# A change to a kernel

A Trainium2 kernel in raw Bass. Each change is traced through the code before it is run; then its result is given, and at the end why.

## The inputs

The reference program's inputs, by name, type and shape:

~~~text
x: float32 [2, 512, 512]
ctx_512: float32 [2, 1024, 128]
g_xattn: float32 [1]
g_ffn: float32 [1]
L0_xattn_Wq: float32 [2048, 512]
L0_xattn_w_kc_q: float32 [16, 128, 384]
L0_xattn_w_kc_kv: float32 [16, 128, 128]
L0_xattn_W_qr: float32 [16, 384, 64]
L0_xattn_W_kr: float32 [16, 128, 64]
L0_xattn_Wo: float32 [512, 2048]
L0_ffn_w1: float32 [2048, 512]
L0_ffn_g1: float32 [512]
L0_ffn_w2: float32 [2048, 512]
L0_ffn_g2: float32 [512]
L0_ffn_w3: float32 [512, 2048]
L0_ffn_g3: float32 [2048]
~~~

## The kernel

This version passes the check below. Parts that the changes do not touch are left out, as marked.

~~~python
from contextlib import ExitStack
import numpy as np
import concourse.bass as bass
from concourse import mybir
ALU = mybir.AluOpType
ACT = mybir.ActivationFunctionType
F32 = mybir.dt.float32
F32R = mybir.dt.float32r
BF16 = mybir.dt.bfloat16
FP8 = mybir.dt.float8e4
I32 = mybir.dt.int32
I16 = mybir.dt.int16
AX_X = mybir.AxisListType.X
P = 128
BATCH, SEQ, DIM = 2, 512, 512
LCTX, DC = 1024, 128
HEADS, HK, DCQ, R = 16, 128, 384, 64
FF = 2048
TOK = BATCH * SEQ
TT = TOK // P
ST = SEQ // P
LT = LCTX // P
DT = DIM // P
QT = DCQ // P
PAIRS = HEADS // 2
UNITS = 2 * HEADS
NF = 512
WPARTS = 4
WHALF = FF // 2
LN_EPS = 1e-05
RMS_EPS = 1e-08
# ... lines 32 to 45 left out
SUM_HALVES, QUANT_HALVES, SUM_PAIRS = 6, 8, 4
# ... lines 47 to 55 left out
        before = task[:2] == ("out", 3)
# ... lines 57 to 80 left out
BANKS = 3
# ... lines 82 to 93 left out
PLACE = {v: {u: PLACE0[v] + i for i, u in enumerate(us)} for v, us in USERS.items()}
# ... lines 95 to 97 left out
def bank_before(variant, user):
    at = PLACE[variant][user] - BANKS
# ... lines 100 to 108 left out
def build(nc, A):
    with ExitStack() as ctx:
        def sb(name, shape, dt=F32):
            return ctx.enter_context(nc.sbuf_tensor(name, shape, dt))
        def pst(name, shape, dt=F32):
            return ctx.enter_context(nc.psum_tensor(name, shape, dt))
        def sem(name):
            return ctx.enter_context(nc.semaphore(name))
        ident = sb("ident", [P, P])
        x_sb = sb("x_sb", [P, TT, DIM])
        small = sb("small", [P, 256])
        wq8 = sb("wq8", [P, 3 * WPARTS, FF], FP8)
        E = sb("E", [P, 2, ST, LCTX])
# ... lines 122 to 135 left out
        minus_half = small[:, 176:184]
# ... lines 137 to 139 left out
        ln2_rstd = small[:, 208:216]
        ln2_nbias = small[:, 216:224]
        ln2_eps = small[:, 224:232]
        ln_nbias = small[:, 248:256]
        ln2_mv = small[:, 232:248].rearrange("p (t c) -> p t c", c=2)
        att = ExitStack()
        def sa(name, shape, dt=F32):
            return att.enter_context(nc.sbuf_tensor(name, shape, dt))
# ... lines 148 to 178 stand in the diff
        qn12 = sb("qn12", [P, 2, 2, DIM], I16)
        q12T = sb("q12T", [P, 2, 2, DT, P], BF16)
# ... lines 181 to 190 stand in the diff
        y_rms = fs[:, 8:16]
        y_am = fs[:, 28:32]
        y_fac = fs[:, 32:36]
        y_deq = fs[:, 36:40]
        h_ms = fs[:, 40:42]
        h_rms = fs[:, 42:44]
        h_am4 = fs[:, 44:52]
# ... lines 198 to 200 left out
        g3 = E[:, 0, 0:2, :].rearrange("p a b -> p (a b)")
        ps_s = pst("ps_s", [P, 2, LCTX])
        ps_ctx = pst("ps_ctx", [P, NF])
        ps_b = pst("ps_b", [P, 3, NF])
        ps_et, ps_side = ps_b[:, 0:2, :], ps_b[:, 2, :]
        ps_s4 = ps_s[:, :, :].rearrange("p a (b c) -> p (a b) c", c=NF)
        halves = E[:, :, :, :].rearrange("p h a b -> p h (a b)")
        xn = halves[:, :, 2 * LCTX:].rearrange("p h (t d) -> p h t d", d=DIM)
        kv_raw = halves[:, :, 0:LCTX].rearrange("p h (l d) -> p h l d", d=DC)
        rot = halves[:, :, LCTX:2 * LCTX].rearrange("p h (l d) -> p h l d", d=DC)
        trig = w_stage[:, 0, 0:LT * DC].rearrange("p (c l d) -> p c l d", c=2, d=DC // 2)
        ld_x, ld_ctx = ([sem(n + str(b)) for b in range(BATCH)] for n in ("ld_x", "ld_ctx"))
        ld_const, ld_gate = sem("ld_const"), sem("ld_gate")
        ld_qw, ld_kr, ld_bw, ld_g = (sem(n) for n in ("ld_qw", "ld_kr", "ld_bw", "ld_g"))
        ld_w = [sem("ld_w0"), sem("ld_w1")]
        dve_pro, pow_done, xn_ready, xnt_psum, xnt_copied = (
            sem(n) for n in ("dve_pro", "pow_done", "xn_ready", "xnt_psum", "xnt_copied"))
        kv_ready = [sem("kv0_ready"), sem("kv1_ready")]
        ln_var, ln_bias, rope_pool, kvlo_ready = (sem(n) for n in ("ln_var", "ln_bias", "rope_pool", "kvlo_ready"))
        kvhi_ready, kvt_psum, kvthi_ready, kvt_ready = (
            sem(n) for n in ("kvhi_ready", "kvt_psum", "kvthi_ready", "kvt_ready"))
        gate_ready, mz_zeroed = sem("gate_ready"), sem("mz_zeroed")
        side_done, side_hi, side_freed = sem("side_done"), sem("side_hi"), sem("side_freed")
        wkhi_ready, wk_ready = sem("wkhi_ready"), sem("wk_ready")
        scores_done, max_done, exp_done, inv_done, scaled = (
            sem(n) for n in ("scores_done", "max_done", "exp_done", "inv_done", "scaled"))
        et_done, ethi_done, et_split, pv_done, ctxhi_done, ctx_done = (
            sem(n) for n in ("et_done", "ethi_done", "et_split", "pv_done", "ctxhi_done", "ctx_done"))
        pool_passed, pe_passed, dve_passed, act_passed = (sem(n) for n in ("pool_passed", "pe_passed", "dve_passed", "act_passed"))
        w_taken, w_total, mean_chain, w_tanh_ready, w_tern_ready = (
            sem(n) for n in ("w_taken", "w_total", "mean_chain", "w_tanh_ready", "w_tern_ready"))
# ... lines 232 to 252 left out
        def next_unit(p, w):
            return unit_ahead(p, w, 1)
        y_ready, yg_ready, yam_ready, yms_ready, yrms_ready, yfac_chain, q12_ready, ydeq_ready = (
            sem(n) for n in ("y_ready", "yg_ready", "yam_ready", "yms_ready", "yrms_ready",
                             "yfac_chain", "q12_ready", "ydeq_ready"))
        t12_done, q12T_ready, gate_done, up_done, sil_done, h_done, hg_done, ham_ready = (
            sem(n) for n in ("t12_done", "q12T_ready", "gate_done", "up_done", "sil_done", "h_done", "hg_done",
                             "ham_ready"))
        hms_ready, hms_scaled, hrms_ready, hfac_chain, q3_ready, t3_done, et_free = (
            sem(n) for n in ("hms_ready", "hms_scaled", "hrms_ready", "hfac_chain", "q3_ready",
                             "t3_done", "et_free"))
        hdeq_ready = sem("hdeq_ready")
        mm3_done, side_read, stored, ffn_chain, atanh_dve, atanh_act, ln2_var, ln2_done, ln2_bias = (
            sem(n) for n in ("mm3_done", "side_read", "stored", "ffn_chain", "atanh_dve", "atanh_act", "ln2_var",
                             "ln2_done", "ln2_bias"))
# ... lines 268 to 279 stand in the diff
                    step(2 * j + k, k, mm=True, norm=True, turn=True, quant=True, out=True)
            step(6, 0, mm=True, turn=True, quant=True, out=True)
# ... lines 282 to 294 stand in the diff
            sp.dma_start(g3, A["g3"].partition_broadcast(P)).then_inc(ld_g, 16)
            with sp.Fori(0, TT) as t:
# ... lines 297 to 375 stand in the diff
                            pe.wait_ge(q3_ready, t - 1)
                        pe.wait_ge(et_free, 2 * t + (a - 5 + ET_FREE0))
                        for b in range(8):
                            last = nc.tensor.transpose(t3[:, a, b, :], qn3[:, k, (8 * a + b) * P:(8 * a + b + 1) * P].bitcast(BF16), identb[:, :])
                        last.then_inc(t3_done, 1)
                if out:
                    pe.wait_ge(et_free, 2 * t + (ET_FREE0 - 2))
                    pe.wait_ge(side_read, t + (SIDE_READ0 - 2))
                    pe.sem_inc(pe_passed, 1)
                    for f in range(FF // P):
                        last = nc.tensor.matmul(ps_side, q3T[:, k, f, :], wq8[:, 2 * DT + f // 4, (f % 4) * NF:(f % 4 + 1) * NF],
                                                start=(f == 0), stop=(f == FF // P - 1))
                    last.then_inc(mm3_done, 1)
            ffn_steps(step, pe.Fori)
        def atanh_act_part(act, i):
            if i == 0:
                act.wait_ge(atanh_dve, 4)
                nc.scalar.activation(f_scr[:, 3:6], f_scr[:, 0:3], ACT.Ln).then_inc(atanh_act, 1)
            else:
                act.wait_ge(atanh_dve, 5)
                nc.scalar.activation(f_scr[:, 6:9], f_atanh, ACT.Tanh).then_inc(atanh_act, 1)
        def norm_act(act, t, k):
            if isinstance(t, int) and t in (-2, 0):
                act.wait_ge(ln2_bias, 1 if t < 0 else 2)
            if not (isinstance(t, int) and t < 0):
# ... lines 401 to 415 stand in the diff
                if norm:
# ... lines 417 to 430 stand in the diff
                        copy_act(q3T[:, k, 8 * a:8 * a + 8, :].rearrange("p c s -> p (c s)"), t3[:, a, :]).then_inc(et_free, 1)
                if quant:
                    if not (isinstance(t, int) and t < 3):
                        act.wait_ge(t3_done, 2 * t - 4)
# ... lines 435 to 446 stand in the diff
            chain_count[0] += 1
            ins.then_inc(ffn_chain, 1)
            dve.wait_ge(ffn_chain, chain_count[0])
        def ln2_stats(dve, i):
            tiles = range(TT)[LN2_GROUPS[i]]
            if i < 2:
                dve.wait_ge(side_freed, side_index(7, "last", ("out", i, 1)) + 1)
            else:
                dve.wait_ge(side_read, SIDE_READ0)
            for t in tiles:
                last = nc.vector.bn_stats(ln_st[:, t, :], x_sb[:, t, :])
            link(dve, last)
            for t in tiles:
                last = nc.vector.bn_aggr(ln2_mv[:, t, :], ln_st[:, t, :])
            link(dve, last)
            cols = LN2_GROUPS[i]
            nc.vector.tensor_scalar(ln2_eps[:, cols], ln2_mv[:, cols, 1], LN_EPS, None, ALU.add).then_inc(ln2_var, 1)
        def ln2_negbias(dve, i):
            cols = LN2_GROUPS[i]
            dve.wait_ge(ln2_done, i + 1)
            nc.vector.scalar_tensor_tensor(ln2_nbias[:, cols], ln2_mv[:, cols, 0], -1.0, ln2_rstd[:, cols], ALU.mult, ALU.mult)\
                .then_inc(ln2_bias, 1)
            link(dve, nc.vector.tensor_tensor(y_ms[:, cols], ln2_rstd[:, cols], ln2_rstd[:, cols], ALU.mult))
            link(dve, nc.vector.tensor_tensor(y_ms[:, cols], y_ms[:, cols], ln2_mv[:, cols, 1], ALU.mult))
            nc.vector.tensor_scalar(y_ms[:, cols], y_ms[:, cols], RMS_EPS, None, ALU.add).then_inc(yms_ready, 1)
        def atanh_part(dve, i):
            one_m, arg = f_scr[:, 9:12], f_scr[:, 0:3]
            if i == 0:
                nc.vector.tensor_scalar(one_m, w_mean, -1.0, 1.0, ALU.mult, ALU.add).then_inc(atanh_dve, 1)
                dve.wait_ge(atanh_dve, 1)
                nc.vector.reciprocal(f_scr[:, 12:15], one_m).then_inc(atanh_dve, 1)
                dve.wait_ge(atanh_dve, 2)
                nc.vector.tensor_scalar(f_scr[:, 15:18], w_mean, 1.0, None, ALU.add).then_inc(atanh_dve, 1)
                dve.wait_ge(atanh_dve, 3)
                nc.vector.tensor_tensor(arg, f_scr[:, 15:18], f_scr[:, 12:15], ALU.mult).then_inc(atanh_dve, 1)
            elif i == 1:
                dve.wait_ge(atanh_act, 1)
                nc.vector.tensor_scalar(f_atanh, f_scr[:, 3:6], 0.5, None, ALU.mult).then_inc(atanh_dve, 1)
                link(dve, nc.vector.tensor_tensor(f_scr[:, 15:18], f_scr[:, 15:18], one_m, ALU.mult))
                link(dve, nc.vector.reciprocal(f_scr[:, 12:15], f_scr[:, 15:18]))
            else:
                dve.wait_ge(atanh_act, 2)
                link(dve, nc.vector.tensor_tensor(f_scr[:, 6:9], w_mean, f_scr[:, 6:9], ALU.subtract))
                link(dve, nc.vector.tensor_tensor(f_scr[:, 6:9], f_scr[:, 6:9], f_scr[:, 12:15], ALU.mult))
                link(dve, nc.vector.tensor_tensor(f_atanh, f_atanh, f_scr[:, 6:9], ALU.add))
                link(dve, nc.vector.tensor_scalar(f_atanh, f_atanh, 1.0 / QMAX, None, ALU.mult))
                link(dve, nc.vector.tensor_scalar(f_w127, f_atanh, g_tanh[:, 1:2], None, ALU.mult))
# ... lines 494 to 501 left out
        def norm_max(dve, t, k):
            dve.wait_ge(yg_ready, 2 * t + 6)
            nc.vector.tensor_reduce(y_am[:, 2 * k:2 * k + 2], yg[:, k, :, :], AX_X, ALU.max,
                                    apply_absolute_value=True).then_inc(yam_ready, 1)
        def norm_quant(dve, t, k):
            dve.wait_ge(yrms_ready, (1 if t < 0 else 2) if isinstance(t, int) and t < 2 else 3)
            dve.wait_ge(yam_ready, t + 3)
            scales(dve, y_am[:, 2 * k:2 * k + 2], fs[:, bass.ds(t + 10, 1)], y_fac[:, 2 * k:2 * k + 2], yfac_chain, 3 * t + 6)
            if not (isinstance(t, int) and t < 0):
                dve.wait_ge(t12_done, t + 1)
            for i in range(2):
                last = nc.vector.tensor_scalar(qn12[:, k, i, :], yg[:, k, i, :], y_fac[:, 2 * k + i:2 * k + i + 1], QMAX,
                                               ALU.mult, ALU.min)
            last.then_inc(q12_ready, 1)
        def norm_deq(dve, t, k):
            if not (isinstance(t, int) and t < 0):
                dve.wait_ge(h_done, 4 * t + 4)
            nc.vector.tensor_tensor(y_deq[:, 2 * k:2 * k + 2], y_am[:, 2 * k:2 * k + 2], f_atanh[:, 0:2], ALU.mult)\
                .then_inc(ydeq_ready, 1)
        def dve_last_outs(dve):
            for s in range(2):
                dve.wait_ge(side_done, LAST_SIDE + s + 1)
                x = x_sb[:, 6 + s, :]
# ... lines 525 to 581 stand in the diff
                    nc.vector.tensor_reduce(h_am[:, n:n + 1], h_am4[:, 4 * n:4 * n + 4], AX_X, ALU.max).then_inc(hfac_chain, 1)
                    dve.wait_ge(hfac_chain, HCH * t - (HCH - 1))
                    scales(dve, h_am[:, n:n + 1], h_rms[:, n:n + 1], h_fac[:, n:n + 1], hfac_chain, HCH * t - (HCH - 1))
# ... lines 585 to 616 stand in the diff
        def load_qw(sp, p):
            sp.dma_start(wkcq_s[:, :, :, :], A["wkcqT"][bass.ds(p, 1)].rearrange("o q h t k -> q (o h) t k")).then_inc(ld_qw, 16)
            sp.dma_start(wqr_s[:, :, :, :], A["wqr"][bass.ds(p, 1)].rearrange("o q h t r -> q (o h) t r")).then_inc(ld_qw, 16)
            sp.dma_start(wq_s[:, :, :], A["wq"][bass.ds(p, 1)].rearrange("o h k d -> k (o h) d")).then_inc(ld_qw, 16)
        def load_kr(sp, p):
            sp.dma_start(wkr_s[:, :, :], A["wkr"][bass.ds(p, 1)].rearrange("o h d r -> d (o h) r")).then_inc(ld_kr, 16)
        def sp_pair(sp, p, variant, mode):
            if variant != "last":
                sp.wait_ge(side_done, 2 if is0(p) else SIDE_PER_PAIR * p + (SIDE_BASE - SIDE_PER_PAIR + ORDER["mid"][("a",)] + 1))
                load_qw(sp, p + 1)
                sp.wait_ge(wk_ready, p + 1)
                load_kr(sp, p + 1)
            if not is0(p):
                sp.wait_ge(side_done, SIDE_PER_PAIR * p + (SIDE_BASE - SIDE_PER_PAIR + ORDER["mid"][("b", 1)] + 1))
            sp.dma_start(wkv_s[:, :, :], A["wkv"][bass.ds(p, 1)].rearrange("o h k d -> k (o h) d")).then_inc(ld_bw, 16)
            sp.dma_start(wo_s[:, :, :], A["woT"][bass.ds(p, 1)].rearrange("o h k d -> k (o h) d")).then_inc(ld_bw, 16)
# ... lines 633 to 642 left out
        def _(sp):
            for b in range(BATCH):
                for t in (ST * b, ST * b + 2):
                    sp.dma_start(x_sb[:, t:t + 2, :], x_dram[:, t:t + 2, :]).then_inc(ld_x[b], 16)
                sp.dma_start(kv_raw[:, b, :, :], ctx_dram[:, b, :, :]).then_inc(ld_ctx[b], 16)
                if b == 0:
                    sp.dma_start(trig, trig_dram).then_inc(ld_ctx[0], 16)
            sp.wait_ge(kv_ready[0], 1)
            sp.wait_ge(kv_ready[1], 1)
            sp_pair(sp, 0, "first", "sum")
            with sp.Fori(1, 4) as p:
                sp_pair(sp, p, "mid", "sum")
            with sp.Fori(4, 7) as p:
# ... lines 656 to 671 stand in the diff
            pool.dma_start(g_raw[:, 1:2], A["g_f"].partition_broadcast(P)).then_inc(ld_gate, 16)
            for b in range(BATCH):
                cols = slice(ST * b, ST * b + ST)
                pool.wait_ge(ln_var, b + 1)
                nc.gpsimd.tensor_tensor(ln_rstd[:, cols], ln_eps[:, cols], minus_half[:, cols], ALU.pow).then_inc(pow_done, 1)
                if b == 0:
                    pool.wait_ge(ld_ctx[0], 32)
                    pool.wait_ge(ld_ctx[1], 16)
                    turn_a, turn_b, scale, add = rope_parts(nc.gpsimd, 1)
# ... lines 681 to 683 left out
                    scale().then_inc(rope_pool, 1)
                    pool.wait_ge(rope_pool, 2)
                    add().then_inc(kv_ready[1], 1)
# ... lines 687 to 692 left out
        def out_matmuls(into, u, s):
            for h in range(2):
                cols = slice((2 * s + h) * P, (2 * s + h + 1) * P)
# ... lines 696 to 699 left out
        def side_matmuls(pe, p, variant, task, into, at=None):
# ... lines 701 to 717 left out
            elif kind == "k":
# ... lines 719 to 722 left out
                cols = slice(j * NF, (j + 1) * NF)
# ... lines 724 to 749 left out
        def score_matmuls(pe, p, w, s):
# ... lines 751 to 754 left out
            for j in range(2):
                cols = slice(j * NF, (j + 1) * NF)
# ... lines 757 to 789 left out
        def pe_pair(pe, p, variant, mean=False):
            for w in range(4):
                tasks = side_tasks(w, variant == "first", variant == "last")
                for c in range(LT):
# ... lines 794 to 805 left out
                    last.then_inc(et_done, 1)
                    ahead, half = SCORE_STEP.get(c, (4, 0))
                    if w + ahead < (4 if variant == "last" else 6) and ahead < 4:
                        if (w + ahead, half) == (2, 0) and not is0(p):
                            pe.wait_ge(side_freed, side_index(p, "mid", max(BATCH1, key=ORDER["mid"].get)) + (1 - SIDE_PER_PAIR))
                        elif (w + ahead, half) == (4, 0):
                            pe.wait_ge(side_freed, side_index(p, variant, max(BATCH0, key=ORDER[variant].get)) + 1)
                        score_matmuls(pe, *unit_ahead(p, w, ahead), half)
                    for back, tile in PV_STEP[c]:
                        if not (variant == "first" and w < back):
                            pv_matmuls(pe, *((p, w - back) if w >= back else (p - 1, 3)), tile)
# ... lines 817 to 822 stand in the diff
                pe.wait_ge(ctx_done, UNITS)
                pe.wait_ge(side_freed, LAST_SIDE)
            out_matmuls(ps_b[:, s % 3, :], 3, s).then_inc(side_done, 1)
        @block.tensor
        def _(pe):
            def task(i):
                side_matmuls(pe, 0, "first", PROLOGUE_TASKS[i], ps_b[:, PRO_BANK[i], :], at=i)
# ... lines 830 to 878 left out
        def copy_act(out, in_):
            return nc.scalar.activation(out, in_, ACT.Copy)
        def side_high(act, p, variant, task, bank_in, at=None):
# ... lines 882 to 884 left out
            if kind == "k":
                _, b, j = task
                cols = slice(j * NF, (j + 1) * NF)
# ... lines 888 to 896 left out
        def exp_tile(act, p, w, t):
            act.wait_ge(max_done, 16 * p + (4 * w + t + 1))
            k = (w % 2) * ST + t
            nc.scalar.activation(E[:, w % 2, t, :], ps_s[:, t % 2, :], ACT.Exp, bias=negmax[:, k:k + 1],
                                 accum_out=rowsum[:, k:k + 1]).then_inc(exp_done, 1)
# ... lines 902 to 904 left out
        def sum_half(act, p, g):
# ... lines 906 to 909 left out
            at = p * 2 + (8 * j + half)
# ... lines 911 to 946 left out
        def _(act):
# ... lines 948 to 972 left out
            for t in range(ST):
# ... lines 974 to 976 left out
                if t in (1, 2):
                    act.wait_ge(ln_bias, 1)
                    for u in (ST, ST + 1) if t == 1 else (ST + 2, ST + 3):
                        nc.scalar.activation(xn[:, 1, u - ST, :], x_sb[:, u, :], ACT.Identity, bias=ln_nbias[:, u:u + 1],
                                             scale=ln_rstd[:, u:u + 1]).then_inc(xn_ready, 1)
# ... lines 982 to 984 left out
            for t, bank_in in zip(range(ST, TT), (ps_ctx[:, :], ps_s4[:, 0, :], ps_s4[:, 1, :], ps_ctx[:, :])):
# ... lines 986 to 989 left out
            kv_high(1)
            act_pair(act, 0, "first", "sum")
            with act.Fori(1, 4) as p:
                act_pair(act, p, "mid", "sum")
# ... lines 994 to 999 stand in the diff
            return nc.vector.tensor_tensor(out, full, hi.bitcast(F32), ALU.subtract)
        def side_low(dve, p, variant, task, bank_in, at=None, hi_at=None):
            kind = task[0]
            if kind in HI_KINDS:
                dve.wait_ge(side_hi, (hi_index(p, variant, task) if at is None else hi_at) + 1)
            else:
                dve.wait_ge(side_done, (side_index(p, variant, task) if at is None else at) + 1)
            if kind == "m":
                nc.vector.tensor_copy(mz[:, 0, 0:R], bank_in[:, 0:R])
                last = nc.vector.tensor_copy(mz[:, 1, R:P], bank_in[:, P:P + R])
            elif kind == "a":
                last = nc.vector.tensor_copy(a_sb[:, :, :].rearrange("p c r -> p (c r)"), bank_in)
            elif kind == "k":
                _, b, j = task
                cols = slice(j * NF, (j + 1) * NF)
# ... lines 1015 to 1038 left out
        def round_half(dve, p, g):
# ... lines 1040 to 1047 left out
            at = p * (WPARTS * FF // 4) + (j * FF // 4 + half * WHALF // 4 - SUM_PAIRS * WPARTS * FF // 4)
# ... lines 1049 to 1079 left out
        def _(dve):
# ... lines 1081 to 1087 left out
            def stats(b):
                cols = slice(ST * b, ST * b + ST)
# ... lines 1090 to 1099 left out
            def kvt_low(g):
                b, hf = divmod(g, 2)
                cols = slice(hf * NF, (hf + 1) * NF)
# ... lines 1103 to 1113 left out
            turn_a, turn_b, scale, add = rope_parts(nc.vector, 0)
# ... lines 1115 to 1196 left out
~~~

## The check

Each version is built for the chip and then run in the instruction-level simulator with its race detector on. The run must end, and the outputs must be finite and agree with the reference within bounds. A version can fail by a data race, a semaphore race, a deadlock, NaN or inf, wrong values, a read of memory that it has not written, or a refusal by the build. The simulator fills memory that was never written with NaN and refuses most reads of bytes that still belong to an earlier tile. The race detector takes semaphore waits and drains, with what follows from them, as order. Queue order serves between TensorE's matmuls and transposes, except in the row-tile case below; on another engine it does not order a compute instruction's write after an earlier compute instruction's read, whatever the distance. It also counts as data races, when nothing orders them, two engines on one PSUM bank and 32-partition quadrant, reads included; two matmuls from different row tiles of one tiling mode into one bank and quadrant; and two Pool instructions in which different Q7 cores both read or both write the same 16 partitions, the cores being counted from each operand's start partition. A wait on an engine's compute instruction covers its earlier compute instructions. Most reads of SBUF or PSUM bytes last written under another tensor's name are refused, padding included.

## Change 1, to the kernel above

~~~diff
--- before.py
+++ after.py
@@ -148,31 +148,31 @@
         xnT = sa("xnT", [P, DT, TOK])
         kvT_hi = sa("kvT_hi", [P, BATCH, LCTX], F32R)
         kvT_lo = sa("kvT_lo", [P, BATCH, LCTX], F32R)
+        k_hi = sa("k_hi", [P, BATCH, LCTX], F32R)
+        k_lo = sa("k_lo", [P, BATCH, LCTX], F32R)
+        q_hi = sa("q_hi", [P, BATCH, SEQ], F32R)
+        q_lo = sa("q_lo", [P, BATCH, SEQ], F32R)
+        wq_s = sa("wq_s", [P, 2, DIM])
+        wkcq_s = sa("wkcq_s", [P, 2, QT, HK])
+        wqr_s = sa("wqr_s", [P, 2, QT, R])
+        w_stage = sa("w_stage", [P, 2, WHALF])
+        w_neg = sa("w_neg", [P, WHALF], BF16)
+        w_tern = sa("w_tern", [P, WHALF], FP8)
+        a_sb = sa("a_sb", [P, DT, P])
+        mz = sa("mz", [P, 2, P])
+        wk_hi = sa("wk_hi", [P, 2, R], F32R)
+        wk_lo = sa("wk_lo", [P, 2, R], F32R)
+        wkr_s = sa("wkr_s", [P, 2, R])
         kv_hi = sa("kv_hi", [P, BATCH, LT, DC], F32R)
         kv_lo = sa("kv_lo", [P, BATCH, LT, DC], F32R)
         et_hi = sa("et_hi", [P, ET_RING, NF], F32R)
         et_lo = sa("et_lo", [P, ET_RING, NF], F32R)
-        k_hi = sa("k_hi", [P, BATCH, LCTX], F32R)
-        k_lo = sa("k_lo", [P, BATCH, LCTX], F32R)
-        q_hi = sa("q_hi", [P, BATCH, SEQ], F32R)
-        q_lo = sa("q_lo", [P, BATCH, SEQ], F32R)
         ctx_hi = sa("ctx_hi", [P, 2, SEQ], F32R)
         ctx_lo = sa("ctx_lo", [P, 2, SEQ], F32R)
-        a_sb = sa("a_sb", [P, DT, P])
-        mz = sa("mz", [P, 2, P])
         b_hi = sa("b_hi", [P, 2, DIM], F32R)
         b_lo = sa("b_lo", [P, 2, DIM], F32R)
-        wk_hi = sa("wk_hi", [P, 2, R], F32R)
-        wk_lo = sa("wk_lo", [P, 2, R], F32R)
-        wq_s = sa("wq_s", [P, 2, DIM])
-        wkcq_s = sa("wkcq_s", [P, 2, QT, HK])
-        wqr_s = sa("wqr_s", [P, 2, QT, R])
         wkv_s = sa("wkv_s", [P, 2, DC])
-        wkr_s = sa("wkr_s", [P, 2, R])
         wo_s = sa("wo_s", [P, 2, DIM])
-        w_stage = sa("w_stage", [P, 2, WHALF])
-        w_neg = sa("w_neg", [P, WHALF], BF16)
-        w_tern = sa("w_tern", [P, WHALF], FP8)
         att.close()
         fs = sb("fs", [P, 64])
         identb = sb("identb", [P, P], BF16)
@@ -181,10 +181,10 @@
         y_f = sb("y_f", [P, 2, DIM])
         yg = sb("yg", [P, 2, 2, DIM])
         g12 = sb("g12", [P, 2, DIM])
-        junk_h = sb("junk_h", [P, FF])
         sil = sb("sil", [P, 2, NF])
         h_f = sb("h_f", [P, 2, FF])
         hg = sb("hg", [P, 2, FF])
+        junk_h = sb("junk_h", [P, FF])
         qn3 = sb("qn3", [P, 2, FF], I16)
         q3T = sb("q3T", [P, 2, FF // P, P], BF16)
         y_ms = fs[:, 0:8]
@@ -268,12 +268,8 @@
         HC = FF // NF
         HCH = 4
         T3_AT = (1, 2)
-        def turn_at(t):
-            return 3 if isinstance(t, int) and t == 0 else 0
         SIDE_READ0, ET_FREE0 = 1, 2
         def ffn_steps(step, loop):
-            step(-1, 1, turn=True)
-            step(0, 0, mm=True, norm=True, turn=True)
             step(1, 1, mm=True, norm=True, turn=True, quant=True)
             with loop(1, 3) as j:
                 for k in (0, 1):
@@ -282,13 +278,27 @@
             step(7, 1, mm=True, quant=True, out=True)
             step(8, 0, quant=True, out=True)
             step(9, 1, out=True)
+        STATS_AT = {(1, 7): 0, (2, 7): 1}
+        NEGBIAS_AT = {(2, 1): 0, (3, 2): 1}
+        NORM_AT = {(2, 2): (-2, 0), (2, 3): (-1, 1), (3, 4): (0, 0)}
+        ROWMAX_AT = {(2, 5): (-2, 0), (3, 1): (-1, 1)}
+        ROWQUANT_AT = {(2, 6): (-2, 0), (3, 2): (-1, 1)}
+        ATANH_DVE_AT = {(2, 1): 0, (2, 7): 1, (3, 0): 2}
+        ATANH_ACT_AT = {(2, 6): 0, (2, 7): 1}
+        ROWDEQ_AT = {(3, 0): (-2, 0), (3, 2): (-1, 1)}
+        TURN_AT = {(3, 0): (-1, 1), (3, 3): (0, 0)}
+        TURNED_AT = {(3, 1): (-1, 1), (3, 4): (0, 0)}
+        GATE_UP_AT = {(3, 2): 0, (3, 4): 1, (3, 5): 2, (3, 7): 3}
+        SILU_AT = {(3, 3): 0, (3, 5): 1, (3, 6): 2}
+        PRODUCT_AT = {(3, 3): 0, (3, 5): 1, (3, 6): 2}
+        HMAX_AT = {(3, 5): 0, (3, 7): 1}
         LN2_GROUPS = (slice(0, 2), slice(2, ST), slice(ST, TT))
         def t12_bank(t):
-            return (ps_s4[:, 3, :] if isinstance(t, int) and t < 0 else ps_ctx[:, :]).bitcast(BF16)
+            return (ps_s4[:, 3, :] if isinstance(t, int) and t < 1 else ps_ctx[:, :]).bitcast(BF16)
         def x_tile(t):
             return x_sb[:, bass.ds(t, 1), :].rearrange("p o d -> p (o d)")
         def ffn_sp(sp):
-            sp.wait_ge(et_done, LT * (UNITS - 2) + 1)
+            sp.wait_ge(et_done, LT * (UNITS - 3) + 1)
             sp.dma_start(g12[:, 0, :], A["g1"].partition_broadcast(P)).then_inc(ld_g, 16)
             sp.dma_start(g12[:, 1, :], A["g2"].partition_broadcast(P)).then_inc(ld_g, 16)
             sp.wait_ge(et_done, LT * (UNITS - 1))
@@ -297,79 +307,103 @@
                 sp.wait_ge(side_read, t + (SIDE_READ0 + 1))
                 sp.dma_start(out_dram[:, bass.ds(t, 1), :], x_sb[:, bass.ds(t, 1), :]).then_inc(stored, 16)
             sp.wait_ge(stored, 16 * TT)
+        def ln2_root(pool, i):
+            cols = LN2_GROUPS[i]
+            pool.wait_ge(ln2_var, i + 1)
+            nc.gpsimd.tensor_tensor(ln2_rstd[:, cols], ln2_eps[:, cols], minus_half[:, cols], ALU.pow).then_inc(ln2_done, 1)
+        def rms_root(pool, i):
+            cols = LN2_GROUPS[i]
+            pool.wait_ge(yms_ready, i + 1)
+            nc.gpsimd.tensor_tensor(y_rms[:, cols], y_ms[:, cols], minus_half[:, cols], ALU.pow).then_inc(yrms_ready, 1)
+        def normed(pool, t, k):
+            if not (isinstance(t, int) and t < 0):
+                pool.wait_ge(q12_ready, t + 1)
+            pool.wait_ge(y_ready, t + 3)
+            for i in range(2):
+                nc.gpsimd.tensor_tensor(yg[:, k, i, :], y_f[:, k, :], g12[:, i, :], ALU.mult).then_inc(yg_ready, 1)
+        def gain(pool, t, k, c):
+            cols = slice(c * NF, (c + 1) * NF)
+            if c == 0 and not (isinstance(t, int) and t < 2):
+                pool.wait_ge(q3_ready, t - 1)
+            pool.wait_ge(h_done, 4 * t + (c + 1))
+            nc.gpsimd.tensor_tensor(hg[:, k, cols], h_f[:, k, cols], g3[:, cols], ALU.mult).then_inc(hg_done, 1)
+        def hidden_root(pool, t, k):
+            ms = h_ms[:, k:k + 1]
+            pool.wait_ge(hms_ready, t + 1)
+            pool.sem_inc(pool_passed, 1)
+            nc.gpsimd.tensor_scalar(ms, ms, 1.0 / FF, RMS_EPS, ALU.mult, ALU.add).then_inc(hms_scaled, 1)
+            pool.wait_ge(hms_scaled, t + 1)
+            nc.gpsimd.tensor_tensor(h_rms[:, k:k + 1], ms, minus_half[:, 0:1], ALU.pow).then_inc(hrms_ready, 1)
+        def ffn_pool_early(pool, t):
+            if t == 1:
+                rms_root(pool, 0)
+                pool.wait_ge(ld_g, 32)
+                normed(pool, -2, 0)
+            elif t == 3:
+                normed(pool, -1, 1)
+                ln2_root(pool, 1)
+                rms_root(pool, 1)
         def ffn_pool(pool):
-            def ln2_root(i):
-                cols = LN2_GROUPS[i]
-                pool.wait_ge(ln2_var, i + 1)
-                nc.gpsimd.tensor_tensor(ln2_rstd[:, cols], ln2_eps[:, cols], minus_half[:, cols], ALU.pow).then_inc(ln2_done, 1)
-            def rms_root(i):
-                cols = LN2_GROUPS[i]
-                pool.wait_ge(yms_ready, i + 1)
-                nc.gpsimd.tensor_tensor(y_rms[:, cols], y_ms[:, cols], minus_half[:, cols], ALU.pow).then_inc(yrms_ready, 1)
-            def inv_root(ms, scaled_sem, ready_sem, n, out, t):
-                pool.sem_inc(pool_passed, 1)
-                nc.gpsimd.tensor_scalar(ms, ms, 1.0 / n, RMS_EPS, ALU.mult, ALU.add).then_inc(scaled_sem, 1)
-                pool.wait_ge(scaled_sem, t + 1)
-                nc.gpsimd.tensor_tensor(out, ms, minus_half[:, 0:1], ALU.pow).then_inc(ready_sem, 1)
-            def normed(t, k):
-                if not (isinstance(t, int) and t < 0):
-                    pool.wait_ge(q12_ready, t + 1)
-                pool.wait_ge(y_ready, t + 3)
-                for i in range(2):
-                    nc.gpsimd.tensor_tensor(yg[:, k, i, :], y_f[:, k, :], g12[:, i, :], ALU.mult).then_inc(yg_ready, 1)
             def step(t, k, mm=False, norm=False, turn=False, quant=False, out=False):
                 if norm:
-                    normed(t, k)
+                    normed(pool, t, k)
                 for c in range(HC if mm else 0):
-                    if mm:
-                        cols = slice(c * NF, (c + 1) * NF)
-                        if c == 0 and not (isinstance(t, int) and t < 2):
-                            pool.wait_ge(q3_ready, t - 1)
-                        pool.wait_ge(h_done, 4 * t + (c + 1))
-                        nc.gpsimd.tensor_tensor(hg[:, k, cols], h_f[:, k, cols], g3[:, cols], ALU.mult).then_inc(hg_done, 1)
+                    gain(pool, t, k, c)
+                    if c == 1 and isinstance(t, int) and t == 1:
+                        ln2_root(pool, 2)
                 if mm:
-                    pool.wait_ge(hms_ready, t + 1)
-                    inv_root(h_ms[:, k:k + 1], hms_scaled, hrms_ready, FF, h_rms[:, k:k + 1], t)
-                if isinstance(t, int) and t == 0:
-                    ln2_root(2)
+                    hidden_root(pool, t, k)
                 if isinstance(t, int) and t == 1:
-                    rms_root(2)
-            ln2_root(0)
-            rms_root(0)
-            ln2_root(1)
-            rms_root(1)
+                    rms_root(pool, 2)
             pool.wait_ge(ld_g, 48)
-            normed(-2, 0)
-            normed(-1, 1)
+            gain(pool, 0, 0, 0)
+            gain(pool, 0, 0, 1)
+            normed(pool, 0, 0)
+            gain(pool, 0, 0, 2)
+            gain(pool, 0, 0, 3)
+            hidden_root(pool, 0, 0)
             ffn_steps(step, pool.Fori)
+        def gate_up(pe, t, k, c):
+            cols = slice(c * NF, (c + 1) * NF)
+            early = isinstance(t, int) and t == 0
+            pe.wait_ge(q12T_ready, 2 if early and c == 1 else t + 1)
+            if not (early and c < 2):
+                pe.wait_ge(h_done, 4 * t + (c - 1))
+            pe.sem_inc(pe_passed, 1)
+            for i, done in ((0, gate_done), (1, up_done)):
+                for d in range(DT):
+                    last = nc.tensor.matmul(ps_s4[:, 2 * i + c % 2, :], q12T[:, k, i, d, :],
+                                            wq8[:, DT * i + d, cols], start=(d == 0), stop=(d == DT - 1))
+                last.then_inc(done, 1)
+        def turn_rows(pe, t, k):
+            pe.wait_ge(q12_ready, t + 2)
+            if not (isinstance(t, int) and t < 0):
+                pe.wait_ge(q12T_ready, t + 1)
+            t12 = t12_bank(t).rearrange("p (i c s) -> p i c s", i=2, c=DT)
+            for i in range(2):
+                for d in range(DT):
+                    last = nc.tensor.transpose(t12[:, i, d, :], qn12[:, 1 - k, i, d * P:(d + 1) * P].bitcast(BF16), identb[:, :])
+            last.then_inc(t12_done, 1)
+        def ffn_pe_early(pe, w, c):
+            if (w, c) in TURN_AT:
+                if TURN_AT[w, c][0] < 0:
+                    pe.wait_ge(exp_done, ST * UNITS)
+                turn_rows(pe, *TURN_AT[w, c])
+            if (w, c) in GATE_UP_AT:
+                if GATE_UP_AT[w, c] == 0:
+                    pe.wait_ge(w_taken, 48)
+                gate_up(pe, 0, 0, GATE_UP_AT[w, c])
         def ffn_pe(pe):
-            pe.wait_ge(w_taken, 48)
             t3 = ps_et.rearrange("p a b -> p (a b)").bitcast(BF16).rearrange("p (a c s) -> p a c s", a=2, c=8)
             def step(t, k, mm=False, norm=False, turn=False, quant=False, out=False):
                 for c in range(HC):
                     if mm:
-                        cols = slice(c * NF, (c + 1) * NF)
-                        pe.wait_ge(q12T_ready, t + 1)
-                        if not (isinstance(t, int) and t == 0 and c < 2):
-                            pe.wait_ge(h_done, 4 * t + (c - 1))
-                        pe.sem_inc(pe_passed, 1)
-                        for i, done in ((0, gate_done), (1, up_done)):
-                            for d in range(DT):
-                                last = nc.tensor.matmul(ps_s4[:, 2 * i + c % 2, :], q12T[:, k, i, d, :],
-                                                        wq8[:, DT * i + d, cols], start=(d == 0), stop=(d == DT - 1))
-                            last.then_inc(done, 1)
-                    if isinstance(t, int) and t == 0 and c == 0:
+                        gate_up(pe, t, k, c)
+                    if isinstance(t, int) and t == 1 and c == 0:
                         for s in range(2):
                             pe_last_out(pe, s)
-                    if turn and c == turn_at(t):
-                        pe.wait_ge(q12_ready, t + 2)
-                        if not (isinstance(t, int) and t < 0):
-                            pe.wait_ge(q12T_ready, t + 1)
-                        t12 = t12_bank(t).rearrange("p (i c s) -> p i c s", i=2, c=DT)
-                        for i in range(2):
-                            for d in range(DT):
-                                last = nc.tensor.transpose(t12[:, i, d, :], qn12[:, 1 - k, i, d * P:(d + 1) * P].bitcast(BF16), identb[:, :])
-                        last.then_inc(t12_done, 1)
+                    if turn and c == 0:
+                        turn_rows(pe, t, k)
                     if out and c in T3_AT:
                         a = T3_AT.index(c)
                         if a == 0:
@@ -401,15 +435,29 @@
                 act.wait_ge(yg_ready, 2 * t + 2)
             nc.scalar.activation(y_f[:, k, :], x_tile(t + 2), ACT.Identity, bias=small[:, bass.ds(t + 218, 1)],
                                  scale=small[:, bass.ds(t + 210, 1)]).then_inc(y_ready, 1)
+        def silu(act, t, k, c):
+            if c == 0:
+                act.wait_ge(ydeq_ready, t + 1)
+            act.wait_ge(gate_done, 4 * t + (c + 1))
+            nc.scalar.activation(sil[:, c % 2, :], ps_s4[:, c % 2, :], ACT.Silu,
+                                 scale=y_deq[:, 2 * k:2 * k + 1]).then_inc(sil_done, 1)
+        def turned_rows(act, t, k):
+            act.wait_ge(t12_done, t + 2)
+            copy_act(q12T[:, 1 - k, :, :, :].rearrange("p i c s -> p (i c s)"), t12_bank(t).bitcast(I16)).then_inc(q12T_ready, 1)
+        def hidden_square(act, t, k):
+            if not (isinstance(t, int) and t < 1):
+                act.wait_ge(hms_ready, t)
+            act.wait_ge(h_done, 4 * t + 4)
+            nc.scalar.activation(junk_h[:, :], h_f[:, k, :], ACT.Square, accum_out=h_ms[:, k:k + 1]).then_inc(hms_ready, 1)
         def ffn_act_early(act, w, c):
-            if w == 2 and c == 7:
-                norm_act(act, -2, 0)
-            elif w == 3 and c == 2:
-                norm_act(act, -1, 1)
-            elif w == 3 and c == 4:
-                atanh_act_part(act, 0)
-            elif w == 3 and c == 7:
-                atanh_act_part(act, 1)
+            if (w, c) in TURNED_AT:
+                turned_rows(act, *TURNED_AT[w, c])
+            if (w, c) in NORM_AT:
+                norm_act(act, *NORM_AT[w, c])
+            if (w, c) in ATANH_ACT_AT:
+                atanh_act_part(act, ATANH_ACT_AT[w, c])
+            if (w, c) in SILU_AT:
+                silu(act, 0, 0, SILU_AT[w, c])
         def ffn_act(act):
             t3 = ps_et.rearrange("p a b -> p (a b)").bitcast(I16).rearrange("p (a c) -> p a c", a=2)
             def step(t, k, mm=False, norm=False, turn=False, quant=False, out=False):
@@ -417,14 +465,9 @@
                     norm_act(act, t, k)
                 for c in range(HC):
                     if mm:
-                        if c == 0:
-                            act.wait_ge(ydeq_ready, t + 1)
-                        act.wait_ge(gate_done, 4 * t + (c + 1))
-                        nc.scalar.activation(sil[:, c % 2, :], ps_s4[:, c % 2, :], ACT.Silu,
-                                             scale=y_deq[:, 2 * k:2 * k + 1]).then_inc(sil_done, 1)
-                    if turn and c == turn_at(t):
-                        act.wait_ge(t12_done, t + 2)
-                        copy_act(q12T[:, 1 - k, :, :, :].rearrange("p i c s -> p (i c s)"), t12_bank(t).bitcast(I16)).then_inc(q12T_ready, 1)
+                        silu(act, t, k, c)
+                    if turn and c == 0:
+                        turned_rows(act, t, k)
                     if out and c in T3_AT:
                         a = T3_AT.index(c)
                         act.wait_ge(t3_done, 2 * t + (a - 3))
@@ -435,12 +478,10 @@
                     act.wait_ge(hfac_chain, HCH * t)
                     nc.scalar.activation(qn3[:, 1 - k, :], hg[:, 1 - k, :], ACT.Copy, scale=h_fac[:, 1 - k:2 - k]).then_inc(q3_ready, 1)
                 if mm:
-                    if not (isinstance(t, int) and t < 1):
-                        act.wait_ge(hms_ready, t)
-                    act.wait_ge(h_done, 4 * t + 4)
-                    nc.scalar.activation(junk_h[:, :], h_f[:, k, :], ACT.Square, accum_out=h_ms[:, k:k + 1]).then_inc(hms_ready, 1)
+                    hidden_square(act, t, k)
                 if isinstance(t, int) and t == 1:
                     act.wait_ge(ln2_bias, 3)
+            hidden_square(act, 0, 0)
             ffn_steps(step, act.Fori)
         chain_count = [0]
         def link(dve, ins):
@@ -525,57 +566,50 @@
                 nc.vector.scalar_tensor_tensor(x, ps_b[:, s % 3, :], g_tanh[:, 0:1], x, ALU.mult, ALU.add)\
                     .then_inc(side_freed if s == 0 else side_read, 1)
             dve.sem_inc(et_free, ET_FREE0)
+        def product(dve, t, k, c):
+            cols = slice(c * NF, (c + 1) * NF)
+            if c == 0 and not (isinstance(t, int) and t < 2):
+                dve.wait_ge(hms_ready, t - 1)
+                dve.wait_ge(hg_done, 4 * t - 4)
+            dve.wait_ge(up_done, 4 * t + (c + 1))
+            dve.wait_ge(sil_done, 4 * t + (c + 1))
+            nc.vector.scalar_tensor_tensor(h_f[:, k, cols], ps_s4[:, 2 + c % 2, :], y_deq[:, 2 * k + 1:2 * k + 2],
+                                           sil[:, c % 2, :], ALU.mult, ALU.mult).then_inc(h_done, 1)
+        def chunk_max(dve, t, k, c):
+            dve.wait_ge(hg_done, 4 * t + (c + 1))
+            nc.vector.tensor_reduce(h_am4[:, 4 * k + c:4 * k + c + 1], hg[:, k, c * NF:(c + 1) * NF], AX_X,
+                                    ALU.max, apply_absolute_value=True).then_inc(ham_ready, 1)
         def ffn_dve_early(dve, w, c):
-            if w == 2 and c == 5:
-                ln2_stats(dve, 0)
-            elif w == 2 and c == 6:
-                ln2_negbias(dve, 0)
-                nc.vector.tensor_copy(identb[:, :], ident[:, :])
-                atanh_part(dve, 0)
-            elif w == 2 and c == 7:
-                ln2_stats(dve, 1)
-            elif w == 3 and c == 0:
-                ln2_negbias(dve, 1)
-            elif w == 3 and c == 4:
-                norm_max(dve, -2, 0)
-                norm_quant(dve, -2, 0)
-            elif w == 3 and c == 6:
-                atanh_part(dve, 1)
-            elif w == 3 and c == 7:
-                atanh_part(dve, 2)
-                norm_deq(dve, -2, 0)
+            at = (w, c)
+            if at in STATS_AT:
+                ln2_stats(dve, STATS_AT[at])
+            if at in NEGBIAS_AT:
+                ln2_negbias(dve, NEGBIAS_AT[at])
+                if NEGBIAS_AT[at] == 0:
+                    nc.vector.tensor_copy(identb[:, :], ident[:, :])
+            if at in ATANH_DVE_AT:
+                atanh_part(dve, ATANH_DVE_AT[at])
+            if at in ROWMAX_AT:
+                norm_max(dve, *ROWMAX_AT[at])
+            if at in ROWQUANT_AT:
+                norm_quant(dve, *ROWQUANT_AT[at])
+            if at in ROWDEQ_AT:
+                norm_deq(dve, *ROWDEQ_AT[at])
+            if at in PRODUCT_AT:
+                product(dve, 0, 0, PRODUCT_AT[at])
+            if at in HMAX_AT:
+                chunk_max(dve, 0, 0, HMAX_AT[at])
         def ffn_dve(dve):
             def step(t, k, mm=False, norm=False, turn=False, quant=False, out=False):
                 n = 1 - k
-                def product(c):
-                    cols = slice(c * NF, (c + 1) * NF)
-                    if c == 0 and not (isinstance(t, int) and t < 2):
-                        dve.wait_ge(hms_ready, t - 1)
-                        dve.wait_ge(hg_done, 4 * t - 4)
-                    dve.wait_ge(up_done, 4 * t + (c + 1))
-                    dve.wait_ge(sil_done, 4 * t + (c + 1))
-                    nc.vector.scalar_tensor_tensor(h_f[:, k, cols], ps_s4[:, 2 + c % 2, :], y_deq[:, 2 * k + 1:2 * k + 2],
-                                                   sil[:, c % 2, :], ALU.mult, ALU.mult).then_inc(h_done, 1)
-                def chunk_max(c):
-                    dve.wait_ge(hg_done, 4 * t + (c + 1))
-                    nc.vector.tensor_reduce(h_am4[:, 4 * k + c:4 * k + c + 1], hg[:, k, c * NF:(c + 1) * NF], AX_X,
-                                            ALU.max, apply_absolute_value=True).then_inc(ham_ready, 1)
                 if mm:
-                    if not (isinstance(t, int) and t < 0):
-                        dve.wait_ge(ydeq_ready, t + 1)
-                    product(0)
-                    if isinstance(t, int) and t == 0:
+                    dve.wait_ge(ydeq_ready, t + 1)
+                    product(dve, t, k, 0)
+                    if isinstance(t, int) and t == 1:
                         dve_last_outs(dve)
-                if isinstance(t, int) and t == 1:
-                    ln2_negbias(dve, 2)
-                if mm:
-                    product(1)
-                    if isinstance(t, int) and t == 0:
-                        norm_max(dve, -1, 1)
-                        norm_quant(dve, -1, 1)
-                        norm_deq(dve, -1, 1)
-                    else:
-                        chunk_max(0)
+                        ln2_stats(dve, 2)
+                    product(dve, t, k, 1)
+                    chunk_max(dve, t, k, 0)
                 if quant:
                     dve.wait_ge(hrms_ready, t)
                     dve.wait_ge(ham_ready, 4 * t)
@@ -585,32 +619,33 @@
                     if not (isinstance(t, int) and t < 2):
                         dve.wait_ge(side_read, t + (SIDE_READ0 - 2))
                     nc.vector.tensor_tensor(h_deq[:, n:n + 1], h_am[:, n:n + 1], f_w127[:, 2:3], ALU.mult).then_inc(hdeq_ready, 1)
-                if norm and not (isinstance(t, int) and t == 0):
+                if norm:
                     norm_max(dve, t, k)
                 if mm:
-                    product(2)
-                    if isinstance(t, int) and t == 0:
-                        chunk_max(0)
-                    chunk_max(1)
-                if mm:
-                    product(3)
-                    if isinstance(t, int) and t == 0:
-                        norm_max(dve, t, k)
+                    product(dve, t, k, 2)
+                    chunk_max(dve, t, k, 1)
+                    product(dve, t, k, 3)
                 if norm:
                     norm_quant(dve, t, k)
                 if mm:
-                    chunk_max(2)
+                    chunk_max(dve, t, k, 2)
                 if norm:
                     norm_deq(dve, t, k)
-                if isinstance(t, int) and t == 0:
-                    ln2_stats(dve, 2)
                 if mm:
-                    chunk_max(3)
+                    chunk_max(dve, t, k, 3)
+                if isinstance(t, int) and t == 1:
+                    ln2_negbias(dve, 2)
                 if out:
                     dve.wait_ge(mm3_done, t - 1)
                     dve.wait_ge(hdeq_ready, t - 1)
                     x = x_tile(t - 2)
                     nc.vector.scalar_tensor_tensor(x, ps_side, h_deq[:, k:k + 1], x, ALU.mult, ALU.add).then_inc(side_read, 1)
+            product(dve, 0, 0, 3)
+            norm_max(dve, 0, 0)
+            norm_quant(dve, 0, 0)
+            chunk_max(dve, 0, 0, 2)
+            norm_deq(dve, 0, 0)
+            chunk_max(dve, 0, 0, 3)
             ffn_steps(step, dve.Fori)
         def halves_before(p, mode):
             return SUM_HALVES * p if mode == "sum" else QUANT_HALVES * p + (SUM_HALVES - QUANT_HALVES) * SUM_PAIRS
@@ -656,16 +691,20 @@
                 sp_pair(sp, p, "mid", "quant")
             sp_pair(sp, 7, "last", None)
             ffn_sp(sp)
-        def pool_unit(pool, p, w):
+        def pool_unit(pool, p, w, last=False):
             for t in range(ST):
                 e = E[:, w % 2, t, :]
                 k = (w % 2) * ST + t
                 pool.wait_ge(inv_done, 16 * p + (4 * w + t + 1))
                 pool.sem_inc(pool_passed, 1)
                 nc.gpsimd.tensor_scalar(e, e, rowinv[:, k:k + 1], 1.0, ALU.mult, ALU.mult).then_inc(scaled, 1)
+                if last:
+                    ffn_pool_early(pool, t)
         def pool_pair(pool, p, last=False):
             for w in range(4 - last):
-                pool_unit(pool, *next_unit(p, w))
+                if last and w == 2:
+                    ln2_root(pool, 0)
+                pool_unit(pool, *next_unit(p, w), last=last and w == 2)
         @block.gpsimd
         def _(pool):
             pool.dma_start(g_raw[:, 0:1], A["g_x"].partition_broadcast(P)).then_inc(ld_gate, 16)
@@ -817,6 +856,8 @@
                     if c in tasks:
                         wait_bank(pe, p, variant, tasks[c])
                         side_matmuls(pe, p, variant, tasks[c], ps_b[:, bank_of(variant, tasks[c]), :])
+                    if variant == "last":
+                        ffn_pe_early(pe, w, c)
         def pe_last_out(pe, s):
             if s == 0:
                 pe.wait_ge(et_split, LT * UNITS)
@@ -994,6 +1035,7 @@
             with act.Fori(4, 7) as p:
                 act_pair(act, p, "mid", "quant")
             act_pair(act, 7, "last", None)
+            silu(act, 0, 0, 3)
             ctx_high(act, 7, 3)
             ffn_act(act)
         def lo_part(out, full, hi):
~~~

### Trace

1. Hunks in order.
- Attention tensors are reordered. `junk_h` moves behind `hg`.
- `ffn_steps` drops steps -1 and 0, and tables place that work in pair 7.
- `t12_bank` uses `ps_s4[:, 3, :]` for t < 1.
- The `g12` load waits for `et_done` 233 instead of 241.
- Pool gets `ffn_pool_early`, with a new `pool.wait_ge(ld_g, 32)`.
- PE, ACT and DVE get `gate_up`, `turn_rows`, `silu`, `turned_rows`, `product` and `chunk_max` inside unit 3 of pair 7.
- `pool_unit` gains `last`. `silu(act, 0, 0, 3)` precedes `ctx_high`.

2. Addresses, in bytes per partition from the start of the released area.
- Old names: xnT 0-16384, kvT_hi to 24576, kvT_lo to 32768, k_hi to 40960, k_lo to 49152, q_hi to 53248, q_lo to 57344, wq_s to 61440, wkcq_s and wqr_s to 66048, w_stage to 74240, w_neg and w_tern to 77312, a_sb to wkr_s to 81920, then kv_hi.
- New names: fs, identb, qn12, q12T to 8704, y_f to 12800, yg to 20992, g12 to 25088, sil to 29184, h_f to 45568, hg to 61952, junk_h to 70144, qn3 to 78336, q3T to 86528.

3. Does an early write hit live attention data? Scores of unit 2 wait for the BATCH1 tasks at `side_index(p, "mid", ...) + (1 - SIDE_PER_PAIR)`, so pair 7's q and k tasks ran in pair 6. xnT and kvT are therefore dead in pair 7. `et_done` 233 is the first transpose of pair 7's unit 1. `product(0,0,1)` writes 31232-33280, the start of k_hi; it waits for `up_done`, and PE reached that point through `pe.wait_ge(exp_done, ST * UNITS)`, 128, so every score is finished. `q3T` reaches kv_hi, but only at t = 3, after all PV matmuls. The layout holds.

4. PSUM bank 3. `turn_rows(-1,1)` at (3,0) writes it after all 128 exps. ACT reads it at (3,1). `turn_rows(0,0)` at (3,3) waits for `q12T_ready` 1. `gate_up` c = 1 uses banks 1 and 3 and waits for `q12T_ready` 2, which the ACT copy at (3,4) gives. c = 2 waits for `h_done` 1 and c = 3 for 2, so banks 0/2 and 1/3 are empty. Step 1, c = 0 waits for `h_done` 3. No bank clash is seen.

5. ps_ctx at t = 1: in PE's step 1 the order is `gate_up`, `pe_last_out`, `turn_rows`. The middle one waits for `ctx_done` UNITS, so the last context has been read first.

6. The early `product` has no `ydeq_ready` wait, yet reads `y_deq` on the engine that wrote it. It waits for `sil_done` 1, and `silu` with c = 0 waits for `ydeq_ready` 1, which closes the same-engine read. `sil[:, 0, :]` is rewritten by `silu` c = 2 after `gate_done` 3, which follows PE's wait for `h_done` 1.

7. Deadlock by hand.
- DVE (1,7) gives `ln2_var` 1. Pool's `ln2_root(0)` gives `ln2_done` 1. DVE (2,1) gives bias and `yms_ready` 1. ACT (2,2) gives `y_ready` 1. Pool after tile 1 gives `yg_ready` 2. DVE (2,5) and (2,6) give `q12_ready` 1.
- ATANH: ACT (2,6) has value 4 from DVE (2,1). DVE (2,7) has `atanh_act` 1 and gives 5. ACT (2,7) answers for DVE (3,0).
- Group 1: Pool after tile 3 needs `ln2_var` 2 from DVE (2,7), then `yms_ready` 2 from DVE (3,2), which needs only `ln2_done` 2.
- Tail: DVE `product` c = 3 lets ACT square, Pool's `hidden_root` gives `hrms_ready` 1, and DVE's step 1 consumes it. Pool's `ln2_root(2)` follows gain c = 1, and DVE issues `ln2_stats(2)` before it needs anything from that root.
- `ln2_stats(0)` at (1,7) needs `side_freed` of ("out", 0, 1). The slot of that task is left out. Stats 1 at (2,7) is unchanged for ("out", 1, 1), which makes the slot plausible. No cycle is visible.

8. `ld_g` now has two thresholds. SP issues three DMAs on it: both halves of `g12` after 233, and `g3` after `sp.wait_ge(et_done, LT * (UNITS - 1))`, 248. The old Pool waited only for 48, the full sum. The new Pool waits for 32 before `normed(pool, -2, 0)` reads `g12`. Can `g3`'s increments help to reach 32? The Trainium skill's DMA page says that completion is not FIFO per issuing engine and that with two DMAs in flight on one semaphore a partial threshold can pass on the later one's increments. SP has no wait on `ld_g` between the loads. So Pool's wait must come before SP's issue of `g3` by another chain.

9. That chain is sought. SP's `g3` follows PE's eighth transpose group of unit 30, in w = 2. That group reads E of unit 2, scaled before Pool entered unit 3. Pool's wait stands after tile 1 of unit 3, and the scalings behind it feed PE only from (3,0). The other exit is `yg_ready` 2, awaited by DVE in `norm_max(-2, 0)` at (2,5). The group of c = 7 presumably needs the split of c = 5. If DVE splits c = 5 before its hook, nothing after the hook is needed; if it splits after it, the chain closes. DVE's loop is left out, as are PE's waits before the transposes. PE's own hook is printed at the end of its step body. No printed line orders the wait of 32 before `g3`'s increments.

10. Operand legality: the new early calls are the old instructions moved. Pool touches only SBUF (`yg`, `hg`, roots). `g3` lies in E half 0, while unit 3 uses half 1, and 248 covers the last read of half 0. Names are written before being read: identb at (2,1), before the transposes at (3,0).

11. Weighing: layout, banks, values and progress close. The open place is `pool.wait_ge(ld_g, 32)`: three unordered DMA completions share one semaphore, and the `g3` increments can meet a wait meant for `g12` unless an unseen DVE order prevents it. The forecast is a semaphore race there, with a pass as the alternative if the left-out lines chain DVE (2,5) to the transposes of (2,7).

Verdict before the run: it fails with a semaphore race (chance of passing: 47 in 100).

### Result

The version failed with a semaphore race.

~~~text
SemaphoreRace: SP (I-310) increments semaphore 109:ld_g from 32 to 48 and is not ordered after Pool (I-537)'s wait for it >= 32, which can be met by SP (I-307) (incremented it to 16), SP (I-308) (incremented it to 32) and also by SP (I-308) (incremented it to 32) and this update: on hardware the wait may pass after either.
~~~

## Trying a fix

Step 8 found it: SP's I-307 and I-308, the `g12` loads, raise `ld_g` to 32, and I-310, the `g3` load, raises it to 48 unordered against Pool's I-537, `pool.wait_ge(ld_g, 32)`. SP must await both `g12` completions before issuing `g3`.

~~~diff
--- before.py
+++ after.py
@@ -303,4 +303,5 @@
             sp.dma_start(g12[:, 1, :], A["g2"].partition_broadcast(P)).then_inc(ld_g, 16)
             sp.wait_ge(et_done, LT * (UNITS - 1))
+            sp.wait_ge(ld_g, 32)
             sp.dma_start(g3, A["g3"].partition_broadcast(P)).then_inc(ld_g, 16)
             with sp.Fori(0, TT) as t:
~~~

With SP waiting for 32, every increment of `g3` comes after all the increments that Pool's wait counts, so that wait means `g12` has landed. The later wait for 48 still counts all three loads. No cycle arises, since the `g12` loads were already issued and need nothing from Pool. The remaining risk is a second fault hidden by this one, in the reordered layout or the left-out loop bodies; a pass is still the likelier result. Chance of passing: 79 in 100.

The patched version passed the check.

The run confirms that this wait closes the race; the patched version was not run on a chip. It cures the fault: `g3` increments `ld_g` only after both `g12` loads are complete. It gives up the overlap of the `g3` load with a `g12` load still in flight. "SP must await both" is too strong: a semaphore for `g3` alone, with Pool's wait for 48 changed to match, is another place to mend.

## Why change 1 failed

For a wait for at least a count, an increment that it did not count is safe when ordered after the wait or after the increments it counted. This rule is the race detector's.

Before the change Pool waited only for 48, the sum of all three loads, so no increment could replace another.

The Trainium skill's DMA page says that DMAs in flight on one semaphore can pass a partial threshold early, with stale data seen on trn2. A chip could thus compute `yg` from a partly landed `g12`. That needs a `g12` load still in flight when `g3` starts, and it was not run.

The trace in hindsight. The forecast was right, by the right cause, found in step 8.

Step 3 is false in "but only at t = 3": the loop calls `step(2 * j + k, k, ... out=True)` from j = 1, k = 0, so `q3T` is first written at t = 2. The layout conclusion is unaffected.

Step 9's "presumably needs the split of c = 5" was a guess over left-out DVE and PE lines. The message settles that doubt: the increment is not ordered after the wait. Step 7's slot for `("out", 0, 1)` also rested on left-out lines. The patched version passed with it unchanged, so no deadlock arose there.

To carry over. When a change adds a wait for part of a DMA semaphore's total, list every DMA that increments it, and check that later ones are issued only after that wait has passed or after the loads it counts have completed, or use a separate semaphore.
